# A change to a kernel

A Trainium2 kernel in Tile. Each change is traced through the code before it is run; then its result is given, and at the end why.

## The inputs

From the reference program:

~~~python
kernel_name = 'mk_hybrid_d1_jaxref_r8_02cb15'
~~~

The reference program's inputs, by name, type and shape:

~~~text
L0_attn_a_x: float32 [2, 1024, 256]
L0_attn_a_w_qkv: float32 [256, 288]
L0_attn_a_b_qkv: float32 [288]
L0_attn_a_w_fc: float32 [256, 256]
L0_attn_a_b_fc: float32 [256]
L0_attn_b_Wq: float32 [256, 256]
L0_attn_b_Wk: float32 [256, 256]
L0_attn_b_Wv: float32 [256, 256]
L0_attn_b_Wo: float32 [256, 256]
L0_ffn_w12: float32 [8, 256, 256]
L0_ffn_w3: float32 [8, 256, 128]
L0_ffn_router_w: float32 [8, 256]
L0_ffn_expert_bias: float32 [8]
L0_ffn_sw1: float32 [1024, 256]
L0_ffn_sw2: float32 [1024, 256]
L0_ffn_sw3: float32 [256, 1024]
~~~

## The kernel

This version passes the check below.

~~~python
from contextlib import ExitStack
import numpy as np
import concourse.bass as bass
import concourse.tile as tile
from concourse import mybir
from concourse.masks import make_identity
from concourse._compat import with_exitstack
F32 = mybir.dt.float32
BF16 = mybir.dt.bfloat16
AF = mybir.ActivationFunctionType
ALU = mybir.AluOpType
AX = mybir.AxisListType
P = 128
BATCH, SEQ, E = 2, 1024, 256
H, D = 16, 16
NG = 4
TB = 512
NTB = BATCH * SEQ // TB
NX, HS, HR = 8, 1024, 128
EC = E // P
NEG = -1e30
R_SHIFT, R_LO, R_HI = 16, 17, 18
@with_exitstack
def tile_block(ctx: ExitStack, tc: tile.TileContext, a: dict, out: bass.AP):
    nc = tc.nc
    const = ctx.enter_context(tc.tile_pool(name="const", bufs=1))
    psum = ctx.enter_context(tc.tile_pool(name="psum", bufs=2, space=bass.MemoryType.PSUM))
    lnp = ctx.enter_context(tc.tile_pool(name="ln", bufs=3))
    xtp = ctx.enter_context(tc.tile_pool(name="xt", bufs=6))
    def ps_pair(name):
        return psum.tile([P, 2, 512], F32, tag="pair", name=name)
    def ps_acc(name):
        return psum.tile([P, 512], F32, tag="acc", name=name)
    def ps_one(name):
        return psum.tile([P, 512], F32, tag="one", name=name)
    xs = []
    for tb in range(NTB):
        t = const.tile([P, TB // P, E], F32, tag=f"x{tb}", name=f"x{tb}")
        nc.sync.dma_start(t, a["x"][tb * TB : (tb + 1) * TB, :].rearrange("(t p) d -> p t d", p=P))
        xs.append(t)
    def load(name, shape, src, eng):
        t = const.tile(shape, F32, tag=name, name=name)
        eng.dma_start(t, src)
        return t
    def rows(ap):
        return ap.rearrange("(c p) n -> p c n", p=P)
    ramp = load("ramp", [2, TB + SEQ], a["ramp"], nc.scalar)
    attn_w = []
    for s, eng in (("a", nc.scalar), ("b", nc.gpsimd)):
        w = {}
        for n in ("wq", "wk", "wv", "wo"):
            src = a[f"{s}_{n}"]
            w[n] = load(f"{s}_{n}", [P, src.shape[0] // P, src.shape[1]], rows(src), eng)
        w["c"] = load(f"{s}_c", list(a[f"{s}_c"].shape), a[f"{s}_c"], eng)
        attn_w.append(w)
    w_sel = load("sel", [P, P], a["sel"], nc.scalar)
    w_r = load("router", [P, EC, NX], rows(a["router"]), nc.gpsimd)
    e_bias = load("ebias", [P, NX], a["ebias"].partition_broadcast(P), nc.gpsimd)
    w_g = load("sw1", [P, EC, HS], rows(a["sw1"]), nc.gpsimd)
    w_u = load("sw2", [P, EC, HS], rows(a["sw2"]), nc.gpsimd)
    w_12 = load("w12", [P, EC, NX * 2 * HR], rows(a["w12"]), nc.gpsimd)
    w_s = load("sw3", [P, HS // P, E], rows(a["sw3"]), nc.gpsimd)
    w_3 = load("w3", [P, NX, E], rows(a["w3"]), nc.gpsimd)
    ident = const.tile([P, P], F32, tag="ident", name="ident")
    make_identity(nc, ident)
    ident_b = const.tile([P, P], BF16, tag="ident_b", name="ident_b")
    make_identity(nc, ident_b)
    masks = {}
    for n, step in (("qk", -1), ("kq", 1)):
        m = const.tile([P, P], BF16, tag=f"m_{n}", name=f"m_{n}")
        nc.gpsimd.memset(m, 0.0)
        nc.gpsimd.affine_select(
            out=m, in_=m, compare_op=ALU.is_ge, fill=NEG, base=0, pattern=[[step, P]], channel_multiplier=-step
        )
        masks[n] = m
    minus_half = const.tile([P, TB // P], F32, tag="mhalf", name="minus_half")
    nc.gpsimd.memset(minus_half, -0.5)
    lower = const.tile([P, NX, NX], F32, tag="lower", name="lower")
    nc.gpsimd.memset(lower, 1.0)
    nc.gpsimd.affine_select(
        out=lower, in_=lower, compare_op=ALU.is_gt, fill=0.0, base=0, pattern=[[1, NX], [-1, NX]], channel_multiplier=0
    )
    nms = []
    for i in range(2):
        t = const.tile([P, SEQ // P, P], F32, tag=f"nm{i}", name=f"nm{i}")
        nc.gpsimd.memset(t, 0.0)
        nms.append(t)
    def layernorm_t(ln, tb):
        x = xs[tb]
        nt = TB // P
        st = lnp.tile([P, nt, 6], F32, tag="st", name=f"st{ln}_{tb}")
        mv = lnp.tile([P, nt, 2], F32, tag="mv", name=f"mv{ln}_{tb}")
        for t in range(nt):
            nc.vector.bn_stats(st[:, t, :], x[:, t, :])
            nc.vector.bn_aggr(mv[:, t, :], st[:, t, :])
        ve = lnp.tile([P, nt], F32, tag="ve", name=f"ve{ln}_{tb}")
        nc.gpsimd.tensor_scalar(ve, mv[:, :, 1], 1e-5, None, ALU.add)
        rstd = lnp.tile([P, nt], F32, tag="rstd", name=f"rstd{ln}_{tb}")
        nc.gpsimd.tensor_tensor(rstd, ve, minus_half, ALU.pow)
        pts = [ps_one(f"pt{ln}_{tb}_{c}") for c in range(EC)]
        for t in range(nt):
            xh = lnp.tile([P, E], F32, tag="xh", name=f"xh{ln}_{tb}_{t}")
            nc.vector.tensor_scalar(
                xh, x[:, t, :], mv[:, t, 0:1], rstd[:, t : t + 1], ALU.subtract, ALU.mult
            )
            for c in range(EC):
                nc.tensor.transpose(pts[c][:, t * P : (t + 1) * P], xh[:, c * P : (c + 1) * P], ident)
        xt = xtp.tile([P, EC, TB], F32, tag="xt", name=f"xt{ln}_{tb}")
        nc.vector.tensor_copy(xt[:, 0, :], pts[0])
        nc.scalar.copy(xt[:, 1, :], pts[1])
        return xt
    def attention(which, ln, w, shared_kv):
        nkt, nqb = SEQ // P, SEQ // TB
        xts = [layernorm_t(ln, tb) for tb in range(NTB)]
        nq = NG if shared_kv else NG * nqb
        c_k = nq * P
        c_v = c_k + P
        c_o = c_v + D
        cst = w["c"]
        kv_shared = {}
        def prep(u):
            b, g4 = u
            s = f"{which}{b}{g4}"
            q = ap.tile([P, SEQ], F32, tag="q", name=f"q{s}", bufs=3)
            new_kv = not shared_kv or g4 == 0
            if new_kv:
                k = ap.tile([P, SEQ], F32, tag="k", name=f"k{s}", bufs=3)
            else:
                k, v = kv_shared[b]
            for qb in range(nqb):
                xt = xts[b * nqb + qb]
                cols = slice(qb * TB, (qb + 1) * TB)
                pq = ps_one(f"pq{s}_{qb}")
                for c in range(EC):
                    nc.tensor.matmul(pq, w["wq"][:, c, g4 * P : (g4 + 1) * P], xt[:, c, :], start=(c == 0), stop=False)
                at = (g4 if shared_kv else g4 * nqb + qb) * P
                nc.tensor.matmul(pq, cst[:, at : at + P], ramp[:, 0:TB], start=False, stop=True)
                nc.scalar.activation(q[:, cols], pq, AF.Copy, scale=D**-0.5)
                if not new_kv:
                    continue
                pk = ps_one(f"pk{s}_{qb}")
                kc = slice(0, P) if shared_kv else slice(g4 * P, (g4 + 1) * P)
                for c in range(EC):
                    nc.tensor.matmul(pk, w["wk"][:, c, kc], xt[:, c, :], start=(c == 0), stop=False)
                nc.tensor.matmul(
                    pk, cst[:, c_k : c_k + P], ramp[:, TB + qb * TB : TB + (qb + 1) * TB], start=False, stop=True
                )
                nc.scalar.copy(k[:, cols], pk)
            if new_kv:
                nh = 1 if shared_kv else NG
                v = ap.tile([P, nkt, nh, 32], F32, tag="v", name=f"v{s}", bufs=2)
                nc.gpsimd.memset(v[:, :, :, D:32], 1.0)
                pv = ps_one(f"pv{s}").rearrange("p (k h d) -> p k h d", k=nkt, d=D)
                vc = slice(0, D) if shared_kv else slice(g4 * NG * D, (g4 + 1) * NG * D)
                for kt in range(nkt):
                    xt = xts[b * nqb + kt // 4]
                    dst = pv[:, kt, 0:nh, :]
                    for c in range(EC):
                        nc.tensor.matmul(
                            dst,
                            xt[:, c, (kt % 4) * P : (kt % 4 + 1) * P],
                            w["wv"][:, c, vc],
                            start=(c == 0),
                            stop=(c == EC - 1 and not shared_kv),
                        )
                    if shared_kv:
                        nc.tensor.matmul(dst, ramp[:, TB : TB + P], cst[:, c_v:c_o], start=False, stop=True)
                nc.vector.tensor_copy(v[:, :, :, 0:D], pv[:, :, 0:nh, :])
                if shared_kv:
                    kv_shared[b] = (k, v)
            return u, q, k, v
        def max_steps(st, n):
            (b, g4), q, k, v = st
            s = f"{which}{b}{g4}"
            nm = nms[n % 2]
            nm_h = nm.rearrange("p t (g r) -> p t g r", r=32)
            mx = ap.tile([P, nkt // 2, 2, NG], F32, tag="mx", name=f"mx{s}", bufs=2)
            max_tiles[n] = mx
            for qt in range(nkt):
                for ck in range(qt // 4 + 1):
                    wd = min(TB, (qt + 1) * P - ck * TB)
                    diag = ck == qt // 4
                    for pr in range(2):
                        sc = ps_pair(f"sa{s}_{qt}_{ck}_{pr}")
                        for j in range(2):
                            r = slice((2 * pr + j) * 32, (2 * pr + j + 1) * 32)
                            nc.tensor.matmul(
                                sc[:, j, 0:wd],
                                q[r, qt * P : (qt + 1) * P],
                                k[r, ck * TB : ck * TB + wd],
                                start=True,
                                stop=not diag,
                            )
                        if diag:
                            for j in range(2):
                                nc.tensor.matmul(sc[:, j, wd - P : wd], ident_b, masks["qk"], start=False, stop=True)
                        hs = slice(2 * pr, 2 * pr + 2)
                        dst = nm_h[:, qt, hs, R_SHIFT] if qt < 4 else mx[:, qt - 4, ck, hs]
                        nc.vector.tensor_reduce(dst, sc[:, :, 0:wd], AX.X, ALU.max, negate=True)
                        yield
        def max_end(st, n):
            (b, g4), q, k, v = st
            s = f"{which}{b}{g4}"
            nm = nms[n % 2]
            nm_h = nm.rearrange("p t (g r) -> p t g r", r=32)
            mx = max_tiles.pop(n)
            nc.vector.tensor_tensor(nm_h[:, nkt // 2 :, :, R_SHIFT], mx[:, :, 0, :], mx[:, :, 1, :], ALU.min)
            for qb in range(nqb):
                pm = ps_one(f"pm{s}_{qb}")
                for t in range(4):
                    nc.tensor.transpose(pm[:, t * P : (t + 1) * P], nm[:, qb * 4 + t, :], ident)
                cols = slice(qb * TB, (qb + 1) * TB)
                nc.vector.tensor_tensor(q[:, cols], q[:, cols], pm, ALU.add)
        outs = {}
        def av_end(st, qb, av):
            (b, g4), q, k, v = st
            s = f"{which}{b}{g4}{qb}"
            u = ap.tile([P, TB], F32, tag="u", name=f"u{s}", bufs=2)
            nc.scalar.copy(u, av)
            pd = ps_one(f"pd{s}")
            nc.tensor.matmul(pd, w_sel, u, start=True, stop=True)
            rc = ap.tile([P, TB], F32, tag="rc", name=f"rc{s}", bufs=2)
            nc.vector.reciprocal(rc, pd)
            ao = ap.tile([P, TB], F32, tag="ao", name=f"ao{s}", bufs=8)
            nc.gpsimd.tensor_tensor(ao, u, rc, ALU.mult)
            outs[b, g4, qb] = ao
            if g4 < NG - 1:
                return
            tb = b * nqb + qb
            aos = [outs.pop((b, g, qb)) for g in range(NG)]
            for t in range(TB // P):
                po = ps_one(f"po{s}_{t}")[:, 0:E]
                for g in range(NG):
                    nc.tensor.matmul(
                        po,
                        aos[g][:, t * P : (t + 1) * P],
                        w["wo"][:, g, :],
                        start=(g == 0),
                        stop=(g == NG - 1 and not shared_kv),
                    )
                if shared_kv:
                    nc.tensor.matmul(po, ramp[:, TB : TB + P], cst[:, c_o : c_o + E], start=False, stop=True)
                nc.vector.tensor_tensor(xs[tb][:, t, :], xs[tb][:, t, :], po, ALU.add)
        def out_steps(st):
            (b, g4), q, k, v = st
            s = f"{which}{b}{g4}"
            for qb in range(nqb):
                av = ps_acc(f"av{s}_{qb}")
                last = 4 * (qb + 1) - 1
                todo = []
                for kb in range(last + 1):
                    c0 = max(0, kb - 4 * qb) * P
                    diag = kb >= 4 * qb
                    for pr in range(2):
                        sc = ps_pair(f"sb{s}_{qb}_{kb}_{pr}")
                        for j in range(2):
                            r = slice((2 * pr + j) * 32, (2 * pr + j + 1) * 32)
                            nc.tensor.matmul(
                                sc[:, j, c0:TB],
                                k[r, kb * P : (kb + 1) * P],
                                q[r, qb * TB + c0 : (qb + 1) * TB],
                                start=True,
                                stop=not diag,
                            )
                        if diag:
                            for j in range(2):
                                nc.tensor.matmul(sc[:, j, c0 : c0 + P], ident_b, masks["kq"], start=False, stop=True)
                        e = ap.tile([P, 2, TB], F32, tag="e", name=f"e{s}_{qb}_{kb}_{pr}", bufs=3)
                        nc.scalar.activation(e[:, :, c0:TB], sc[:, :, c0:TB], AF.Exp)
                        todo.append((kb, pr, c0, e))
                        if len(todo) > 1:
                            weigh(av, v, last, *todo.pop(0))
                        yield
                weigh(av, v, last, *todo.pop(0))
                av_end(st, qb, av)
        def weigh(av, v, last, kb, pr, c0, e):
            for j in range(2):
                g = 2 * pr + j
                nc.tensor.matmul(
                    av[g * 32 : (g + 1) * 32, c0:TB],
                    v[:, kb, 0 if shared_kv else g, :],
                    e[:, j, c0:TB],
                    start=(kb == 0),
                    stop=(kb == last),
                )
        max_tiles = {}
        with tc.tile_pool(name=f"attn_{which}", bufs=2) as ap:
            units = [(b, g4) for b in range(BATCH) for g4 in range(NG)]
            st = prep(units[0])
            before = None
            for n in range(len(units) + 1):
                now, after = (st, None) if n < len(units) else (None, None)
                lead = max_steps(now, n) if now else iter(())
                trail = out_steps(before) if before else iter(())
                done = object()
                i = 0
                while True:
                    x, y = next(lead, done), next(trail, done)
                    i += 1
                    if i == 12 and n + 1 < len(units):
                        after = prep(units[n + 1])
                    if x is done and y is done:
                        break
                if now:
                    max_end(now, n)
                before, st = now, after
    def routing(ln, tb, xt):
        nt = TB // P
        pr = ps_one(f"pr{ln}_{tb}")[:, 0 : nt * NX].rearrange("p (t e) -> p t e", e=NX)
        for t in range(nt):
            for c in range(EC):
                nc.tensor.matmul(
                    pr[:, t, :], xt[:, c, t * P : (t + 1) * P], w_r[:, c, :], start=(c == 0), stop=(c == EC - 1)
                )
        n = f"{ln}_{tb}"
        sg = fp.tile([P, nt, NX], F32, tag="sg", name=f"sg{n}", bufs=2)
        nc.scalar.activation(sg, pr, AF.Sigmoid)
        sel = fp.tile([P, nt, NX], F32, tag="selc", name=f"selc{n}", bufs=2)
        nc.vector.tensor_tensor(sel, sg, e_bias.unsqueeze(1).broadcast_to([P, nt, NX]), ALU.add)
        full = [P, nt, NX, NX]
        other = sel.unsqueeze(2).broadcast_to(full)
        own = sel.unsqueeze(3).broadcast_to(full)
        gt = fp.tile(full, F32, tag="gt", name=f"gt{n}", bufs=2)
        nc.vector.tensor_tensor(gt, other, own, ALU.is_gt)
        eq = fp.tile(full, F32, tag="eq", name=f"eq{n}", bufs=2)
        nc.vector.tensor_tensor(eq, other, own, ALU.is_equal)
        nc.vector.tensor_tensor(eq, eq, lower.unsqueeze(1).broadcast_to(full), ALU.mult)
        nc.vector.tensor_tensor(gt, gt, eq, ALU.add)
        rank = fp.tile([P, nt, NX], F32, tag="rank", name=f"rank{n}", bufs=2)
        nc.vector.tensor_reduce(rank, gt, AX.X, ALU.add)
        top = fp.tile([P, nt, NX], F32, tag="top", name=f"top{n}", bufs=2)
        nc.vector.scalar_tensor_tensor(top, rank, 1.5, sg, ALU.is_lt, ALU.mult)
        tot = fp.tile([P, nt], F32, tag="tot", name=f"tot{n}", bufs=2)
        nc.vector.tensor_reduce(tot, top, AX.X, ALU.add)
        nc.vector.tensor_scalar(tot, tot, 1e-9, None, ALU.add)
        rt = fp.tile([P, nt], F32, tag="rt", name=f"rt{n}", bufs=2)
        nc.vector.reciprocal(rt, tot)
        comb = fp.tile([P, nt, NX], F32, tag="comb", name=f"comb{n}", bufs=3)
        nc.vector.tensor_tensor(comb, top, rt.unsqueeze(2).broadcast_to([P, nt, NX]), ALU.mult)
        return comb
    def hidden(n, w1, c1, w2, c2, xt):
        gu = ps_pair(f"gu{n}")
        for j, (wt, c0) in enumerate(((w1, c1), (w2, c2))):
            for c in range(EC):
                nc.tensor.matmul(
                    gu[:, j, :], wt[:, c, c0 : c0 + P], xt[:, c, :], start=(c == 0), stop=(c == EC - 1)
                )
        sl = fp.tile([P, TB], F32, tag="sl", name=f"sl{n}", bufs=3)
        nc.scalar.activation(sl, gu[:, 0, :], AF.Sigmoid)
        nc.vector.tensor_tensor(sl, sl, gu[:, 0, :], ALU.mult)
        h = fp.tile([P, TB], F32, tag="h", name=f"h{n}", bufs=24)
        nc.vector.tensor_tensor(h, sl, gu[:, 1, :], ALU.mult)
        return h
    def ffn_start(ln, tb):
        xt = layernorm_t(ln, tb)
        return xt, routing(ln, tb, xt)
    def ffn(ln, last):
        nsh = HS // P
        nxt = ffn_start(ln, 0)
        for tb in range(NTB):
            xt, comb = nxt
            hs = [hidden(f"{ln}_{tb}_{i}", w_g, i * P, w_u, i * P, xt) for i in range(nsh)]
            if tb + 1 < NTB:
                nxt = ffn_start(ln, tb + 1)
            he = [
                hidden(f"{ln}_{tb}_e{x}", w_12, x * 2 * HR, w_12, x * 2 * HR + HR, xt) for x in range(NX)
            ]
            for t in range(TB // P):
                cols = slice(t * P, (t + 1) * P)
                x = xs[tb][:, t, :]
                po = ps_acc(f"ps{ln}_{tb}_{t}")[:, 0:E]
                for i in range(nsh):
                    nc.tensor.matmul(po, hs[i][:, cols], w_s[:, i, :], start=(i == 0), stop=(i == nsh - 1))
                nc.vector.tensor_tensor(x, x, po, ALU.add)
                for e0 in range(0, NX, 2):
                    pe = ps_acc(f"pe{ln}_{tb}_{t}_{e0}").rearrange("p (k d) -> p k d", k=2)
                    for k in range(2):
                        nc.tensor.matmul(pe[:, k, :], he[e0 + k][:, cols], w_3[:, e0 + k, :], start=True, stop=True)
                    for k in range(2):
                        e = e0 + k
                        nc.vector.scalar_tensor_tensor(
                            x, pe[:, k, :], comb[:, t, e : e + 1], x, ALU.mult, ALU.add
                        )
            if last:
                nc.sync.dma_start(
                    out[tb * TB : (tb + 1) * TB, :].rearrange("(t p) d -> p t d", p=P), xs[tb]
                )
    attention("a", 0, attn_w[0], True)
    with tc.tile_pool(name="ffn1", bufs=2) as fp:
        ffn(1, False)
    attention("b", 2, attn_w[1], False)
    with tc.tile_pool(name="ffn2", bufs=2) as fp:
        ffn(3, True)
def _heads_cols(w):
    r = np.zeros((w.shape[0], H, 32), np.float32)
    r[:, :, :D] = w.reshape(w.shape[0], H, D)
    return r.reshape(w.shape[0], H * 32)
def _arrays(i):
    i = {k: np.asarray(v) for k, v in i.items()}
    a = {}
    a["x"] = i["L0_attn_a_x"].reshape(BATCH * SEQ, E)
    w, bias = i["L0_attn_a_w_qkv"], i["L0_attn_a_b_qkv"]
    a["a_wq"] = _heads_cols(w[:, :E])
    wk = np.zeros((E, 4, 32), np.float32)
    wk[:, :, :D] = w[:, None, E : E + D]
    a["a_wk"] = wk.reshape(E, P)
    a["a_wv"] = w[:, E + D :]
    a["a_wo"] = _heads_cols(i["L0_attn_a_w_fc"].T).T
    ones = np.zeros((2, P), np.float32).reshape(2, 4, 32)
    ones[1, :, R_SHIFT] = 1.0
    ck = ones.copy()
    ck[1, :, :D] = bias[None, E : E + D]
    tail = np.zeros((2, D + E), np.float32)
    tail[1, :D] = bias[E + D :]
    tail[1, D:] = i["L0_attn_a_b_fc"]
    cq = np.zeros((2, H * 32), np.float32)
    cq[1:] = _heads_cols(bias[None, :E])
    a["a_c"] = np.concatenate([cq, ck.reshape(2, P), tail], 1)
    a["b_wq"] = _heads_cols(i["L0_attn_b_Wq"].T)
    a["b_wk"] = _heads_cols(i["L0_attn_b_Wk"].T)
    a["b_wv"] = i["L0_attn_b_Wv"].T
    a["b_wo"] = _heads_cols(i["L0_attn_b_Wo"]).T
    slope = (0.5 ** (np.arange(1, H + 1) * 8.0 / H) * D**0.5).astype(np.float32).reshape(NG, 4)
    cq = np.zeros((2, NG, 2, 4, 32), np.float32)
    cq[0, :, :, :, R_SHIFT] = -slope[:, None, :]
    cq[1, :, 0, :, R_LO] = slope
    cq[1, :, 1, :, R_HI] = slope
    ck = ones.copy()
    ck[0, :, R_LO] = ck[0, :, R_HI] = 1.0
    ck[1, :, R_LO], ck[1, :, R_HI] = -TB // 2, -TB - TB // 2
    a["b_c"] = np.concatenate([cq.reshape(2, -1), ck.reshape(2, P)], 1)
    pos = np.concatenate([np.arange(TB) - TB // 2, np.arange(SEQ)])
    a["ramp"] = np.stack([pos, np.ones(TB + SEQ)]).astype(np.float32)
    sel = np.zeros((4, 32, 4, 32), np.float32)
    for g in range(4):
        sel[g, D, g, :] = 1.0
    a["sel"] = sel.reshape(P, P)
    a["router"] = i["L0_ffn_router_w"].T
    a["ebias"] = i["L0_ffn_expert_bias"]
    a["sw1"], a["sw2"], a["sw3"] = (i[f"L0_ffn_sw{k}"].T for k in (1, 2, 3))
    a["w12"] = i["L0_ffn_w12"].transpose(2, 0, 1).reshape(E, NX * 2 * HR)
    a["w3"] = i["L0_ffn_w3"].transpose(0, 2, 1).reshape(NX * HR, E)
    return {k: np.ascontiguousarray(v) for k, v in a.items()}
def kernel(**inputs):
    import concourse.bacc as bacc
    from concourse.bass_utils import run_bass_kernel_spmd
    nc = bacc.Bacc("TRN2", target_bir_lowering=False, num_devices=1)
    arrays, args = {}, {}
    for name, v in _arrays(inputs).items():
        arrays[f"in_{name}_dram"] = v
        args[name] = nc.dram_tensor(f"in_{name}_dram", v.shape, mybir.dt.from_np(v.dtype), kind="ExternalInput").ap()
    out = nc.dram_tensor("out_0_dram", (BATCH * SEQ, E), F32, kind="ExternalOutput").ap()
    with tile.TileContext(nc) as tc:
        tile_block(tc, args, out)
    r = run_bass_kernel_spmd(nc, [arrays], core_ids=[0])
    return r.results[0]["out_0_dram"].reshape(BATCH, SEQ, E)
~~~

## The check

Each version is built for the chip and then run in the instruction-level simulator with its race detector on. The run must end, and the outputs must be finite and agree with the reference within bounds. A version can fail by a data race, a semaphore race, a deadlock, NaN or inf, wrong values, a read of memory that it has not written, or a refusal by the build. The simulator fills memory that was never written with NaN and refuses most reads of bytes that still belong to an earlier tile. Tile gives a tile its slot at its first write; tiles of one tag take their slots in the order in which the code first writes them, while other ready work may be reordered; a deadlock over slots is found when the kernel is built.

## Change 1, to the kernel above

~~~diff
--- before.py
+++ after.py
@@ -6,7 +6,6 @@
 from concourse.masks import make_identity
 from concourse._compat import with_exitstack
 F32 = mybir.dt.float32
-BF16 = mybir.dt.bfloat16
 AF = mybir.ActivationFunctionType
 ALU = mybir.AluOpType
 AX = mybir.AxisListType
@@ -24,15 +23,17 @@
 def tile_block(ctx: ExitStack, tc: tile.TileContext, a: dict, out: bass.AP):
     nc = tc.nc
     const = ctx.enter_context(tc.tile_pool(name="const", bufs=1))
-    psum = ctx.enter_context(tc.tile_pool(name="psum", bufs=2, space=bass.MemoryType.PSUM))
     lnp = ctx.enter_context(tc.tile_pool(name="ln", bufs=3))
     xtp = ctx.enter_context(tc.tile_pool(name="xt", bufs=6))
-    def ps_pair(name):
-        return psum.tile([P, 2, 512], F32, tag="pair", name=name)
-    def ps_acc(name):
-        return psum.tile([P, 512], F32, tag="acc", name=name)
-    def ps_one(name):
-        return psum.tile([P, 512], F32, tag="one", name=name)
+    def psum_pool(name, pairs, accs, ones):
+        pool = ctx_psum.enter_context(tc.tile_pool(name=name, bufs=1, space=bass.MemoryType.PSUM))
+        def pair(n):
+            return pool.tile([P, 2, 512], F32, tag="pair", name=n, bufs=pairs)
+        def acc(n):
+            return pool.tile([P, 512], F32, tag="acc", name=n, bufs=accs)
+        def one(n):
+            return pool.tile([P, 512], F32, tag="one", name=n, bufs=ones)
+        return pair, acc, one
     xs = []
     for tb in range(NTB):
         t = const.tile([P, TB // P, E], F32, tag=f"x{tb}", name=f"x{tb}")
@@ -63,11 +64,9 @@
     w_3 = load("w3", [P, NX, E], rows(a["w3"]), nc.gpsimd)
     ident = const.tile([P, P], F32, tag="ident", name="ident")
     make_identity(nc, ident)
-    ident_b = const.tile([P, P], BF16, tag="ident_b", name="ident_b")
-    make_identity(nc, ident_b)
     masks = {}
     for n, step in (("qk", -1), ("kq", 1)):
-        m = const.tile([P, P], BF16, tag=f"m_{n}", name=f"m_{n}")
+        m = const.tile([P, P], F32, tag=f"m_{n}", name=f"m_{n}")
         nc.gpsimd.memset(m, 0.0)
         nc.gpsimd.affine_select(
             out=m, in_=m, compare_op=ALU.is_ge, fill=NEG, base=0, pattern=[[step, P]], channel_multiplier=-step
@@ -97,17 +96,17 @@
         nc.gpsimd.tensor_scalar(ve, mv[:, :, 1], 1e-5, None, ALU.add)
         rstd = lnp.tile([P, nt], F32, tag="rstd", name=f"rstd{ln}_{tb}")
         nc.gpsimd.tensor_tensor(rstd, ve, minus_half, ALU.pow)
-        pts = [ps_one(f"pt{ln}_{tb}_{c}") for c in range(EC)]
+        pt = ps_pair(f"pt{ln}_{tb}")
         for t in range(nt):
             xh = lnp.tile([P, E], F32, tag="xh", name=f"xh{ln}_{tb}_{t}")
             nc.vector.tensor_scalar(
                 xh, x[:, t, :], mv[:, t, 0:1], rstd[:, t : t + 1], ALU.subtract, ALU.mult
             )
             for c in range(EC):
-                nc.tensor.transpose(pts[c][:, t * P : (t + 1) * P], xh[:, c * P : (c + 1) * P], ident)
+                nc.tensor.transpose(pt[:, c, t * P : (t + 1) * P], xh[:, c * P : (c + 1) * P], ident)
         xt = xtp.tile([P, EC, TB], F32, tag="xt", name=f"xt{ln}_{tb}")
-        nc.vector.tensor_copy(xt[:, 0, :], pts[0])
-        nc.scalar.copy(xt[:, 1, :], pts[1])
+        nc.vector.tensor_copy(xt[:, 0, :], pt[:, 0, :])
+        nc.scalar.copy(xt[:, 1, :], pt[:, 1, :])
         return xt
     def attention(which, ln, w, shared_kv):
         nkt, nqb = SEQ // P, SEQ // TB
@@ -127,25 +126,31 @@
                 k = ap.tile([P, SEQ], F32, tag="k", name=f"k{s}", bufs=3)
             else:
                 k, v = kv_shared[b]
+            pq = ps_pair(f"pq{s}")
             for qb in range(nqb):
                 xt = xts[b * nqb + qb]
-                cols = slice(qb * TB, (qb + 1) * TB)
-                pq = ps_one(f"pq{s}_{qb}")
                 for c in range(EC):
-                    nc.tensor.matmul(pq, w["wq"][:, c, g4 * P : (g4 + 1) * P], xt[:, c, :], start=(c == 0), stop=False)
+                    nc.tensor.matmul(
+                        pq[:, qb, :], w["wq"][:, c, g4 * P : (g4 + 1) * P], xt[:, c, :], start=(c == 0), stop=False
+                    )
                 at = (g4 if shared_kv else g4 * nqb + qb) * P
-                nc.tensor.matmul(pq, cst[:, at : at + P], ramp[:, 0:TB], start=False, stop=True)
-                nc.scalar.activation(q[:, cols], pq, AF.Copy, scale=D**-0.5)
-                if not new_kv:
-                    continue
-                pk = ps_one(f"pk{s}_{qb}")
+                nc.tensor.matmul(pq[:, qb, :], cst[:, at : at + P], ramp[:, 0:TB], start=False, stop=True)
+            nc.scalar.activation(q, pq.rearrange("p q n -> p (q n)"), AF.Copy, scale=D**-0.5)
+            if new_kv:
+                pk = ps_pair(f"pk{s}")
                 kc = slice(0, P) if shared_kv else slice(g4 * P, (g4 + 1) * P)
-                for c in range(EC):
-                    nc.tensor.matmul(pk, w["wk"][:, c, kc], xt[:, c, :], start=(c == 0), stop=False)
-                nc.tensor.matmul(
-                    pk, cst[:, c_k : c_k + P], ramp[:, TB + qb * TB : TB + (qb + 1) * TB], start=False, stop=True
-                )
-                nc.scalar.copy(k[:, cols], pk)
+                for qb in range(nqb):
+                    xt = xts[b * nqb + qb]
+                    for c in range(EC):
+                        nc.tensor.matmul(pk[:, qb, :], w["wk"][:, c, kc], xt[:, c, :], start=(c == 0), stop=False)
+                    nc.tensor.matmul(
+                        pk[:, qb, :],
+                        cst[:, c_k : c_k + P],
+                        ramp[:, TB + qb * TB : TB + (qb + 1) * TB],
+                        start=False,
+                        stop=True,
+                    )
+                nc.scalar.copy(k, pk.rearrange("p q n -> p (q n)"))
             if new_kv:
                 nh = 1 if shared_kv else NG
                 v = ap.tile([P, nkt, nh, 32], F32, tag="v", name=f"v{s}", bufs=2)
@@ -169,6 +174,8 @@
                 if shared_kv:
                     kv_shared[b] = (k, v)
             return u, q, k, v
+        def hide(blk, order):
+            nc.vector.tensor_tensor(blk, blk, masks[order].unsqueeze(1).broadcast_to([P, 2, P]), ALU.add)
         def max_steps(st, n):
             (b, g4), q, k, v = st
             s = f"{which}{b}{g4}"
@@ -189,11 +196,10 @@
                                 q[r, qt * P : (qt + 1) * P],
                                 k[r, ck * TB : ck * TB + wd],
                                 start=True,
-                                stop=not diag,
+                                stop=True,
                             )
                         if diag:
-                            for j in range(2):
-                                nc.tensor.matmul(sc[:, j, wd - P : wd], ident_b, masks["qk"], start=False, stop=True)
+                            hide(sc[:, :, wd - P : wd], "qk")
                         hs = slice(2 * pr, 2 * pr + 2)
                         dst = nm_h[:, qt, hs, R_SHIFT] if qt < 4 else mx[:, qt - 4, ck, hs]
                         nc.vector.tensor_reduce(dst, sc[:, :, 0:wd], AX.X, ALU.max, negate=True)
@@ -205,12 +211,10 @@
             nm_h = nm.rearrange("p t (g r) -> p t g r", r=32)
             mx = max_tiles.pop(n)
             nc.vector.tensor_tensor(nm_h[:, nkt // 2 :, :, R_SHIFT], mx[:, :, 0, :], mx[:, :, 1, :], ALU.min)
-            for qb in range(nqb):
-                pm = ps_one(f"pm{s}_{qb}")
-                for t in range(4):
-                    nc.tensor.transpose(pm[:, t * P : (t + 1) * P], nm[:, qb * 4 + t, :], ident)
-                cols = slice(qb * TB, (qb + 1) * TB)
-                nc.vector.tensor_tensor(q[:, cols], q[:, cols], pm, ALU.add)
+            pm = ps_pair(f"pm{s}").rearrange("p q n -> p (q n)")
+            for t in range(nkt):
+                nc.tensor.transpose(pm[:, t * P : (t + 1) * P], nm[:, t, :], ident)
+            nc.vector.tensor_tensor(q, q, pm, ALU.add)
         outs = {}
         def av_end(st, qb, av):
             (b, g4), q, k, v = st
@@ -260,11 +264,10 @@
                                 k[r, kb * P : (kb + 1) * P],
                                 q[r, qb * TB + c0 : (qb + 1) * TB],
                                 start=True,
-                                stop=not diag,
+                                stop=True,
                             )
                         if diag:
-                            for j in range(2):
-                                nc.tensor.matmul(sc[:, j, c0 : c0 + P], ident_b, masks["kq"], start=False, stop=True)
+                            hide(sc[:, :, c0 : c0 + P], "kq")
                         e = ap.tile([P, 2, TB], F32, tag="e", name=f"e{s}_{qb}_{kb}_{pr}", bufs=3)
                         nc.scalar.activation(e[:, :, c0:TB], sc[:, :, c0:TB], AF.Exp)
                         todo.append((kb, pr, c0, e))
@@ -385,12 +388,15 @@
                 nc.sync.dma_start(
                     out[tb * TB : (tb + 1) * TB, :].rearrange("(t p) d -> p t d", p=P), xs[tb]
                 )
-    attention("a", 0, attn_w[0], True)
-    with tc.tile_pool(name="ffn1", bufs=2) as fp:
-        ffn(1, False)
-    attention("b", 2, attn_w[1], False)
-    with tc.tile_pool(name="ffn2", bufs=2) as fp:
-        ffn(3, True)
+    for ln in range(4):
+        with ExitStack() as ctx_psum:
+            if ln % 2 == 0:
+                ps_pair, ps_acc, ps_one = psum_pool(f"psum{ln}", 3, 1, 1)
+                attention("ab"[ln // 2], ln, attn_w[ln // 2], ln == 0)
+            else:
+                ps_pair, ps_acc, ps_one = psum_pool(f"psum{ln}", 2, 2, 2)
+                with tc.tile_pool(name=f"ffn{ln}", bufs=2) as fp:
+                    ffn(ln, ln == 3)
 def _heads_cols(w):
     r = np.zeros((w.shape[0], H, 32), np.float32)
     r[:, :, :D] = w.reshape(w.shape[0], H, D)
~~~

### Trace

1. The hunks in order.
   - `BF16` is dropped.
   - One PSUM pool becomes `psum_pool(name, pairs, accs, ones)`, built per layer.
   - `ident_b` is dropped and the two masks become F32.
   - `layernorm_t` uses one pair tile `pt` in place of two "one" tiles.
   - `prep` holds `pq` and `pk` as pair tiles, with one evacuation each.
   - A new `hide` adds the mask on VectorE inside PSUM.
   - `max_steps` and `out_steps` lose the mask matmuls, and `stop` becomes True.
   - `max_end` uses one pair tile `pm` and one add.
   - The driver becomes a loop over `ln`.

2. Names. `psum_pool` reads `ctx_psum`, which is bound by `with ExitStack() as ctx_psum` in the same function `tile_block`. It is first called inside that `with`, so the closure cell is filled. `ps_pair, ps_acc, ps_one = psum_pool(...)` binds locals of `tile_block`. `layernorm_t`, `attention`, `routing` and `hidden` look them up at call time, after the binding. `fp` is bound before `ffn(ln, ln == 3)`. `BF16` and `ident_b` have no remaining use: both matmuls with `ident_b` are in removed lines. The four calls are attention a with ln 0 and shared True, ffn 1 False, attention b with ln 2 and shared False, and ffn 3 True. These are the old arguments.

3. PSUM banks. In attention, a pair is 2 × 2 KiB, so 3 pairs take 6 banks, plus 1 acc and 1 one: 8. In ffn, 2 × 2 + 2 + 2 = 8. The Trainium skill's PSUM page gives 8 banks per partition, so both layouts fill it exactly. The old pool is closed by the ExitStack before the next opens, so the sum is never 16. The first tiles of psum1 reuse psum0's banks, and the pool release carries the dependency on the last readers, just as the attention and ffn SBUF pools already follow each other.

4. SBUF, in bytes per partition.
   - x takes 16384 and ramp 6144.
   - The a weights take 4096+1024+128+4096+3648 = 12992.
   - The b weights take 4096+4096+2048+4096+4608 = 18944.
   - sel, router and ebias take 608.
   - sw1, sw2, w12, sw3 and w3 take 8192+8192+16384+8192+8192 = 49152.
   - ident takes 512, the masks 1024, mhalf (padded) 32, lower 256 and nms 8192.
   - Const total: 114240.
   - ln: 3 × (96+32+32+32+1024) = 3648. xt: 24576.
   - attn: q 12288, k 12288, v 8192, mx 256, u 4096, rc 4096, ao 16384, e 12288, together 69888.
   - Sum: 212352.
   
   The limit is about 208 KiB, about 212,800, so a few hundred bytes remain. The old sum was 212096, so the growth is 256 (masks +512, `ident_b` −256). This is tight, and the usable size is only given as approximate, but the printed numbers fit. The ffn pool is near 61 KB and smaller than the attention pool.

5. Does `acc` with one slot, or `one` with one slot, make a cycle? In `out_steps`, av for qb 0 is first written by `weigh`. It is last read by `nc.scalar.copy(u, av)` in `av_end`, before av for qb 1 is written in code order. The trail of a later unit starts after the earlier trail ended. For `one`, `pd` is read by `reciprocal` before `po` is written. Each `po{s}_{t}` is read by its add before the next one. In `prep`, `pv` is copied to v before anything else of that tag. At i == 12 both generators stand at a yield, and neither holds a `one` tile there. No tile of these tags waits on a later one.

6. Pair slots. At a yield in `max_steps` the reduce has been issued. At a yield in `out_steps` the Exp has been issued, and `todo` holds only e. So when `prep` at i == 12 asks for `pq` and then `pk`, no pair is open in code order. `pq` is read before `pk` is written. `pm` in `max_end` is filled by 8 transposes and read once. In `layernorm_t`, `pt` stays open over four trips needing only xh, which has 3 slots and is consumed by the transposes of each trip. The e tag has 3 slots with at most two alive. No cycle closes.

7. The `prep` values. For qb 0 and qb 1 the groups go to `pq[:, 0, :]` and `pq[:, 1, :]`. These are separate banks, each with start at c == 0 and stop at the ramp matmul, so no start flag clears the other's bits. `pq.rearrange("p q n -> p (q n)")` gives [128, 1024], matching q [P, SEQ], and column qb*512 + n is the old `cols`. `pk` follows the same pattern, with ramp offset 512 + qb*512 as before. One ScalarE read over two banks is legal: the advanced-details page says several PSUM banks may be read by one instruction.

8. `hide`: operands and engine. Output and in0 are a PSUM block [P, 2, P] in fp32. in1 is `masks[order].unsqueeze(1).broadcast_to([P, 2, P])` in SBUF. The Trainium skill's PSUM page allows at most one PSUM tensor input and wants a 4-byte dtype on writes; both hold. In-place and elementwise, the access is the same on both sides, so no element is overwritten before its read.

9. `hide`: which columns, and is it ordered? For qt = 0, ck = 0, wd = 128, block 0:128. For qt = 5, ck = 1, wd = min(512, 256) = 256, block 128:256. For qt = 7, ck = 1, wd = 512, block 384:512. All lie in the columns just written. In the transposed pass, kb = 5, qb = 1 gives c0 = 128 and block 128:256 inside c0:512. "qk" keeps p − j ≥ 0 (query row, key column) and "kq" keeps j − p ≥ 0. An identity matmul produced the same mask in the same orientation. A masked score is about −1e30, finite; Exp gives 0 and the row max ignores it. Tile sees matmul, then add, then reduce or Exp on one tile and adds the semaphores, including VectorE to ScalarE for `sc` in `out_steps`. A same-engine add then reduce is a read after write too, and it is tracked the same way.

10. Are the accumulate bits disturbed by the VectorE write? VectorE neither sets nor clears them, and no matmul accumulates onto `sc` afterwards. The next user of the bank begins with `start=True`. That holds for `pq`, `pk`, `gu` and the score tiles.

11. `max_end`. `pm[:, t*P:(t+1)*P]` for t = 0..7 spans 1024 columns. t = 3 ends at 512 and t = 4 starts bank 2, so no transpose crosses a bank. `nm[:, t, :]` equals the old `nm[:, qb*4+t, :]`. R_SHIFT is written for t 0..3 by the reduces and for 4..7 by the min, and the rest is memset to 0. The add reads one PSUM input and q, which is legal.

12. `layernorm_t`: VectorE copies `pt[:, 0, :]` and ScalarE copies `pt[:, 1, :]`. These are different banks, so both may run at once without a collision. The float masks come from `memset` and `affine_select` on F32, as `lower` already does.

13. Weighing. No fault was followed to the end. The closest number is the SBUF margin of a few hundred bytes. The riskiest new access is the in-place add in `hide` between the score matmul and its reader. It is closed by being traced on the same `sc` tile, with one PSUM input in fp32. The forecast is that the version passes, with a small residue for the space limit and the single-slot tags.

Verdict before the run: it passes the check (chance of passing: 88 in 100).

### Result

The version passed the check.

## Why change 1 passed

A near version produced NaN or inf:

~~~text
NonfiniteError: dt.float32@sbb00_0_0_0_4922_set:[[1024, 128], [1, 1024]]_acted has 5 nonfinite elements, 0.003814697265625%
~~~

From that version to this one (the hunks that bear on the fault; 7 others are left out):

~~~diff
--- before.py
+++ after.py
@@ -63,10 +65,12 @@
     ident = const.tile([P, P], F32, tag="ident", name="ident")
     make_identity(nc, ident)
-    mask = const.tile([P, P], F32, tag="mask", name="mask")
-    nc.gpsimd.memset(mask, 0.0)
-    nc.gpsimd.affine_select(
-        out=mask, in_=mask, compare_op=ALU.is_ge, fill=NEG, base=0, pattern=[[-1, P]], channel_multiplier=1
-    )
-    zero = nc.gpsimd.to_reg(0.0)
+    masks = {}
+    for n, step in (("qk", -1), ("kq", 1)):
+        m = const.tile([P, P], F32, tag=f"m_{n}", name=f"m_{n}")
+        nc.gpsimd.memset(m, 0.0)
+        nc.gpsimd.affine_select(
+            out=m, in_=m, compare_op=ALU.is_ge, fill=NEG, base=0, pattern=[[step, P]], channel_multiplier=-step
+        )
+        masks[n] = m
     minus_half = const.tile([P, TB // P], F32, tag="mhalf", name="minus_half")
     nc.gpsimd.memset(minus_half, -0.5)
@@ -165,4 +175,6 @@
                     kv_shared[b] = (k, v)
             return u, q, k, v
+        def hide(blk, order):
+            nc.vector.tensor_tensor(blk, blk, masks[order].unsqueeze(1).broadcast_to([P, 2, P]), ALU.add)
         def max_steps(st, n):
             (b, g4), q, k, v = st
@@ -258,16 +267,8 @@
                                 stop=True,
                             )
+                        if diag:
+                            hide(sc[:, :, c0 : c0 + P], "kq")
                         e = ap.tile([P, 2, TB], F32, tag="e", name=f"e{s}_{qb}_{kb}_{pr}", bufs=3)
                         nc.scalar.activation(e[:, :, c0:TB], sc[:, :, c0:TB], AF.Exp)
-                        if diag:
-                            nc.gpsimd.affine_select(
-                                out=e[:, :, c0 : c0 + P],
-                                in_=e[:, :, c0 : c0 + P],
-                                compare_op=ALU.is_ge,
-                                fill=zero,
-                                base=0,
-                                pattern=[[0, 2], [1, P]],
-                                channel_multiplier=-1,
-                            )
                         todo.append((kb, pr, c0, e))
                         if len(todo) > 1:
~~~

The easiest break is the second score pass. In `out_steps` the scores of keys after the query are computed, although the row maximum that `max_end` subtracts through `R_SHIFT` was taken over masked scores only, so nothing bounds the future ones. The code decides it: in attention b the ALiBi rows add slope × (key − query). The first head's slope is 0.5^0.5 ≈ 0.707, and 0.707 × 127 ≈ 89.8, above about 88.7 where fp32 exp overflows.

The near version ran `nc.scalar.activation(e[:, :, c0:TB], sc[:, :, c0:TB], AF.Exp)` first and zeroed the future entries afterwards with `nc.gpsimd.affine_select(... fill=zero ...)`. The message names `sbb00_0_0_0`, the diagonal tile of attention b with qb, kb and pr all 0, in its `_acted` result: 5 of 128 × 1024 = 131072 elements, the printed 0.003814697265625%. That the five belong to the steepest head at the largest key − query is likely; the message gives no positions.

Here `hide(sc[:, :, c0 : c0 + P], "kq")` stands before the Exp. It adds −1e30 while the values are finite, and Exp returns 0. The earlier passing kernel had the same protection in its `masks["kq"]` matmul.

The trace in hindsight. The forecast was right. Step 9 decided it: "Exp gives 0" for a masked score, with the order matmul, add, Exp. It did not say that unmasked future scores would overflow, so the reason for that order was missed, and the last step ranked `hide` only as an ordering risk. Recounted, the SBUF sum is 212352 of about 212,800 bytes, a few hundred left, and PSUM is 8 banks in both layouts. Step 3's pool release between layers and step 4's approximate limit rested on builder behaviour not printed; the pass settles both for the build and the simulator. The pass also settles the single-slot tags of step 5. The chip was not run.

To carry over. When a causal mask moves from matmul to another engine, check that it still lands before the Exp wherever the subtracted maximum covers only masked scores, and bound the future scores, position bias included, against fp32 overflow.
